# A change to a kernel

A Trainium2 kernel in raw Bass. Each change is traced through the code before it is run; then its result is given, and at the end why.

## The inputs

From the reference program:

~~~python
kernel_name = 'mk_gps_d1_gnn_r8_305a37'
~~~

The reference program's inputs, by name, type and shape:

~~~text
x: float32 [12500, 256]
src: int32 [200000]
dst: int32 [200000]
L0_gnn_weight: float32 [256, 256]
L0_gnn_attn_l: float32 [4, 64]
L0_gnn_attn_r: float32 [4, 64]
L0_mix_Wq: float32 [256, 256]
L0_mix_Wk: float32 [256, 256]
L0_mix_Wv: float32 [256, 256]
L0_mix_Wm: float32 [256, 256]
L0_mix_W1: float32 [512, 512]
L0_mix_W2: float32 [512, 256]
L0_mix_g1: float32 [256]
L0_mix_b1: float32 [256]
L0_mix_g2: float32 [256]
L0_mix_b2: float32 [256]
L0_ffn_sW1: float32 [256, 256]
L0_ffn_sb1: float32 [256]
L0_ffn_sW2: float32 [256, 128]
L0_ffn_sb2: float32 [128]
L0_ffn_sW3: float32 [128, 256]
L0_ffn_sb3: float32 [256]
L0_ffn_eW1: float32 [4, 256, 128]
L0_ffn_eb1: float32 [4, 128]
L0_ffn_eW2: float32 [4, 128, 64]
L0_ffn_eb2: float32 [4, 64]
L0_ffn_eW3: float32 [4, 64, 256]
L0_ffn_eb3: float32 [4, 256]
L0_ffn_gW: float32 [256, 4]
L0_ffn_gb: float32 [4]
~~~

## The kernel

This version passes the check below. Parts that the changes do not touch are left out, as marked.

~~~python
import math
from contextlib import ExitStack
import concourse.bass as bass
from concourse import mybir
F32 = mybir.dt.float32
F32R = mybir.dt.float32r
I32 = mybir.dt.int32
ALU = mybir.AluOpType
ACT = mybir.ActivationFunctionType
AXX = mybir.AxisListType.X
N_NODES = 12500
C = 256
HEADS, HEAD_CH = 4, 64
MIX_HEADS, MIX_CH = 8, 32
EXPERTS, TOPK = 4, 2
LN_EPS, ATT_EPS = 1e-5, 1e-6
P = 128
R = 128
T = 4
GR = R * T
NG = -(-N_NODES // GR)
LAST_T = 2
LAST_R = (N_NODES - (NG - 1) * GR) // LAST_T
LAST_AT = (NG - 1) * GR
CK = C // P
BANK = 512
LINE, HALF_LINE = 64, 32
MOVING, HELD = 0, 1
XT_W = C + HEADS
XA_W = XT_W + HEADS
KX_W = C + 2
XA_PITCH = KX_PITCH = 288
QUAD = 32
PARTS = (0, 8, 16)
E1_BANKS, Q_BANK, MT2_BANK = (4, 6, 7, 1), 2, 2
LAST_E1, LAST_OUT, S2_BANK = (6, 2, 3, 4), (6, 7, 2, 3), 7
END_E1, END_OUT, END_LOGITS, END_LOGITS_AT = (1, 5, 3, 6), (0, 1), 4, 2 * P
W_AT, W_TOTAL = {}, 0
for _name, _chunks, _cols in (("Wq", 2, 256), ("W1", 4, 512), ("W2", 4, 256), ("sW1", 2, 256), ("sW2", 2, 128),
                              ("sW3", 1, 256), ("eW1", 8, 128), ("eW3", 2, 256)):
    W_AT[_name] = (W_TOTAL, _cols)
    W_TOTAL += _chunks * _cols
SEMAPHORES = (
    "base", "den", "den_rows", "dx", "e1_mm", "e1_relu", "e2_hi", "e2_lo", "e2_mm", "e2_relu", "e2g",
    "g_hi", "g_split", "gate_rows", "gates", "gath0", "gath1", "gb", "gnn", "gw", "h_lo", "h_mm", "h_relu", "hb_mm", "ident", "lg", "lg_mm", "lt_mm",
    "idx0", "idx1", "k_exp", "kden", "k_hi", "k_mm", "k_split", "kf", "kvT", "kv_mm", "kx", "kxT", "kxs", "kxt_mm", "mT",
    "mT_hi", "m_mm", "m_norm", "masks", "mt", "mv_m", "mv_x1", "mv_y", "mv_z", "out", "out_mm", "p1_act",
# ... lines 48 to 54 stand in the diff
def gps_layer(nc, A):
    ctx = ExitStack()
    with ctx:
        used = [0]
        def sb(name, shape, dt=F32, stack=ctx, side=None):
            lines = -(-4 * math.prod(shape[1:]) // LINE)
            if side is not None and used[0] % 2 != side:
                stack.enter_context(nc.sbuf_tensor(name + "_side", [P, LINE // 4], F32))
                used[0] += 1
            made = stack.enter_context(nc.sbuf_tensor(name, shape, dt))
            if -(-4 * math.prod(shape[1:]) // HALF_LINE) % 2:
                stack.enter_context(nc.sbuf_tensor(name + "_fill", [P, HALF_LINE // 4], F32))
            used[0] += lines
            return made
        S = {name: ctx.enter_context(nc.semaphore("s_" + name)) for name in SEMAPHORES}
        def tiles(g):
            return LAST_T if isinstance(g, int) and g == NG - 1 else T
        def nodes(g):
            return LAST_R if isinstance(g, int) and g == NG - 1 else R
        def pair_of(pair, t):
            return (2 * pair, 2 * pair + 1) if t == T else (pair,)
        def xn_done(groups):
            return T * (NG - 1) + LAST_T if isinstance(groups, int) and groups == NG else T * groups
        def due(count):
            return not isinstance(count, int) or count > 0
        table_xt = nc.dram_tensor("table_xt", [N_NODES, XT_W], F32)
        table_al = nc.dram_tensor("table_al", [N_NODES, HEADS], F32)
        def rows_of_groups(ap):
            return (ap[0:LAST_AT].rearrange("(g p j) n -> g p (j n)", p=R, j=T),
                    ap[LAST_AT:N_NODES].rearrange("(p j) n -> p (j n)", j=LAST_T))
        def group_of(rows, g):
            return rows[1] if nodes(g) == LAST_R else rows[0][g]
        xt_rows, al_rows = rows_of_groups(table_xt.ap()), rows_of_groups(table_al.ap())
        xT_hi_rows = nc.dram_tensor("xT_hi_table", [NG, P, CK * GR], F32).ap()
        xT_lo_rows = nc.dram_tensor("xT_lo_table", [NG, P, CK * GR], F32).ap()
        rn_rows = nc.dram_tensor("rn_table", [NG, R, 2 * T], F32).ap()
        x_rows, out_rows = rows_of_groups(A["x"]), rows_of_groups(A["out"])
        def flat(t):
            return t[:].rearrange("p j n -> p (j n)")
# ... lines 94 to 113 left out
        neg_half = sb("neg_half", [R, T])
        eps = sb("eps", [R, T])
        scale_rows = sb("scale_rows", [R, T, QUAD])
        rn1 = [sb(f"rn1_{n}", [R, 2, T]) for n in range(2)]
        rn2 = [sb(f"rn2_{n}", [R, 2, T]) for n in range(2)]
        xb = [sb(f"xb{n}", [R, T, C]) for n in range(2)]
        bn = [sb(f"bn_{n}", [R, T, 6]) for n in "xmyz"]
        mv = [sb(f"mv_{n}", [R, T, 2]) for n in "xmyzv"]
        rs = [sb(f"rs_{n}", [R, T]) for n in "xmyzv"]
        nm = [sb(f"nm_{n}", [R, T]) for n in "xmyzv"]
        veps = [sb(f"veps_{n}", [R, T]) for n in "xmyzv"]
        nmean = [sb(f"nmean_{n}", [R, T]) for n in "xmyzv"]
        LX, LM, LY, LZ = (0, 4), 1, 2, 3
        for n in range(2):
            nm[LX[n]] = rn1[n][:, 1, :]
        ctx0, before_ctx0 = ExitStack(), used[0]
        wk_raw = sb("wk_raw", [P, CK, C], stack=ctx0)
# ... lines 131 to 148 left out
        x1T_hi = [sb(f"x1T_hi{n}", [P, CK, GR], F32R, stack=ctx1, side=HELD) for n in range(2)]
# ... lines 150 to 160 left out
        xn1 = [sb(f"xn1_{n}", [R, T, C], stack=ctx1) for n in range(2)]
        xr_hi = [sb(f"xr_hi{n}", [R, T, KX_PITCH], F32R, stack=ctx1, side=MOVING) for n in range(2)]
# ... lines 163 to 175 left out
        xmid = [sb(f"xmid{n}", [R, T, C]) for n in range(2)]
# ... lines 177 to 234 left out
                step(i, i % 2)
        def dma16(v, par):
            return 16 * (v // 2 + 1) if isinstance(v, int) else 8 * (v - par) + 16
        def in_two(dma, out, in_, sem, rows=R):
            at = (rows - 1) // 16 * 16
            dma.dma_start(out[0:at], in_[0:at]).then_inc(S[sem], 16)
            dma.dma_start(out[at:rows], in_[at:rows]).then_inc(S[sem], 16)
        def load_idx(sp, v, par):
            n, t = nodes(v), tiles(v)
            for k, of in enumerate((src_rows, dst_rows)):
                sp.dma_start(idx[par][0:n, k, 0:t], group_of(of, v)).then_inc(S[f"idx{par}"], 16)
        def wr(name, chunks):
            at, cols = W_AT[name]
            return w_raw[:, at:at + chunks * cols].rearrange("p (c n) -> p c n", c=chunks)
        def rows_of(name):
            return A[name].rearrange("(c p) n -> p c n", p=P)
        def column(name):
            return A[name].rearrange("(c p) -> p c", p=P)
        plain_parts = [(0, W_AT["W1"][0] + 2 * 512), (W_AT["sW1"][0], W_AT["eW1"][0] + 2 * 128),
                       (W_AT["eW1"][0] + 2 * 128, W_TOTAL)]
        def leave_phase1(eng):
            eng.wait_ge(S["p1_pe"], 1)
            eng.wait_ge(S["p1_act"], 1)
            eng.wait_ge(S["p1_dve"], 1)
            eng.wait_ge(S["p1_pool"], 1)
        @block.sync
        def _(sp):
            def load_x(v, par, prefix):
                in_two(sp, flat(xb[par])[:, 0:tiles(v) * C], group_of(x_rows, v), f"{prefix}{par}", nodes(v))
            def store_xT(v, par):
                sp.wait_ge(S["x1T"], v + 1)
                sp.dma_start(xT_hi_rows[v], flat(x1T_hi[par]).bitcast(F32)).then_inc(S[f"xo{par}"], 16)
                sp.dma_start(xT_lo_rows[v], flat(x1T_lo[par]).bitcast(F32)).then_inc(S[f"xo{par}"], 16)
                in_two(sp, rn_rows[v], flat(rn1[par]), f"xo{par}")
            def load_xT(v, par):
                sp.dma_start(flat(xT_hi[par]).bitcast(F32), xT_hi_rows[v]).then_inc(S[f"xl{par}"], 16)
                sp.dma_start(flat(xT_lo[par]).bitcast(F32), xT_lo_rows[v]).then_inc(S[f"xl{par}"], 16)
            def load_rn(v, par):
                in_two(sp, flat(rn2[par]), rn_rows[v], f"y{par}")
# ... lines 274 to 281 stand in the diff
            sp.dma_start(attn_bc[:, 1, :], A["L0_gnn_attn_l"].rearrange("h d -> (h d)").partition_broadcast(P)).then_inc(
                S["w_first"], 16)
            sp.wait_ge(S["xn1"], T)
            load_x(2, 0, "x")
            def load(to, of):
                sp.dma_start(to, of, allow_slow_non_contiguous=True).then_inc(S["w_later"], 16)
            def load_weights(v):
                if v == 2:
                    load(wr("Wq", 2), rows_of("L0_mix_Wq"))
                elif v == 3:
                    load(wr("W1", 4)[:, 0:2, :], rows_of("L0_mix_W1")[:, 0:2, :])
                elif v == 4:
                    load(wr("W1", 4)[:, 2:4, :], rows_of("L0_mix_W1")[:, 2:4, :])
                elif v == 5:
                    load(wr("W2", 4), rows_of("L0_mix_W2"))
                elif v == 6:
                    load(wr("sW1", 2), rows_of("L0_ffn_sW1"))
                    load(wr("sW2", 2), rows_of("L0_ffn_sW2"))
                elif v == 7:
                    load(wr("sW3", 1), rows_of("L0_ffn_sW3"))
                    load(wr("eW3", 2), A["L0_ffn_eW3"].rearrange("e g n -> (e g) n").rearrange(
                        "(q p) n -> p q n", p=P))
                elif v == 8:
                    load(wr("eW1", 8), A["L0_ffn_eW1"].rearrange("e (c p) n -> p (e c) n", p=P))
                elif v == 9:
                    load(wv[:], rows_of("L0_mix_Wv"))
                    load(gw_raw[:], rows_of("L0_ffn_gW"))
                elif v == 10:
                    load(wm[:], rows_of("L0_mix_Wm"))
                    load(g1_col[:], column("L0_mix_g1"))
                elif v == 11:
                    load(b1_col[:], column("L0_mix_b1"))
                    load(s1_bias[:], column("L0_ffn_sb1"))
                    load(s2_bias[:], column("L0_ffn_sb2"))
                elif v == 12:
                    load(e1_bias[:], A["L0_ffn_eb1"].rearrange("e p -> p e"))
                    load(e2_bias[:], A["L0_ffn_eb2"].rearrange("e g -> (e g)").rearrange("(q p) -> p q", p=P))
                elif v == 13:
                    load(g2_bc[:], A["L0_mix_g2"].partition_broadcast(R))
# ... lines 321 to 328 left out
            def phase1(v, par):
                if not isinstance(v, int) or v + 3 < NG:
                    sp.wait_ge(S["xn1"], xn_done(v + 2))
                    load_x(v + 3, 1 - par, "x")
                elif v + 2 <= NG:
                    sp.wait_ge(S["xn1"], xn_done(v + 2))
                    load_x((v + 3) % 2, (v + 3) % 2, "y")
                    load_idx(sp, (v + 3) % 2, (v + 3) % 2)
                if isinstance(v, int) and v == NG - 3:
                    sp.wait_ge(S["xo0"], 4 * dma16(NG - 3, 0))
                    load_xT(0, 0)
                    load_rn(0, 0)
                if isinstance(v, int) and v == NG - 2:
                    sp.wait_ge(S["xo1"], 4 * dma16(NG - 2, 1))
# ... lines 343 to 354 left out
            sp.wait_ge(S["xo0"], 4 * dma16(NG - 1, 0))
            sp.wait_ge(S["xo1"], 4 * dma16(NG - 2, 1))
# ... lines 357 to 361 left out
            def phase2(i, par, a=True, c=True, more=True, next_xT=True):
                if next_xT:
                    sp.wait_ge(S["xT_free"], i)
# ... lines 365 to 368 left out
                if c:
                    if due(i - 1):
                        sp.wait_ge(S["out"], i - 1)
                    in_two(sp, out_rows[0][i - 2], flat(xmid[par]), f"st{par}")
# ... lines 373 to 378 left out
            sp.wait_ge(S["xT_free"], 1)
# ... lines 380 to 391 left out
            for pair in range(2):
                cols = slice(pair * C, (pair + 1) * C)
                sp.wait_ge(S["t_out"], pair + 1)
                in_two(sp, out_rows[1][:, cols], flat(xmid[0])[:, cols], "st0", LAST_R)
# ... lines 396 to 398 left out
        def _(pe):
            def transposes(src, b, done, norm=None, before=0, t=T):
# ... lines 401 to 406 left out
                last.then_inc(S[done], 1)
            def tile(t, c, j):
                return t[:, c, j * R:(j + 1) * R]
            def p1_transpose(v, par):
                if due(v):
                    pe.wait_ge(S["x1T"], v)
                transposes(xn1[par], 0, "x1t", "xn1", T * v, tiles(v))
            def p1_k(v, par):
                pe.wait_ge(S["x1T"], v + 1)
# ... lines 416 to 418 left out
                for j in range(t):
                    for c in range(CK):
                        last = split_mm(pe, rowt(2, j, t), (tile(x1T_hi[par], c, j), tile(x1T_lo[par], c, j)),
                                        (wk_hi[:, c, :], wk_lo[:, c, :]), c == 0, c == CK - 1)
                last.then_inc(S["k_mm"], 1)
            def p1_table(v, par, pair):
                if due(2 * v + pair):
                    pe.wait_ge(S["xts"], 2 * v + pair)
                for j in pair_of(pair, tiles(v)):
                    for c in range(CK):
                        last = split_mm(pe, psum[0:R, 4 + j % 2, 0:XA_W],
                                        (tile(x1T_hi[par], c, j), tile(x1T_lo[par], c, j)),
                                        (wx_hi[:, c, 0:XA_W], wx_lo[:, c, 0:XA_W]), c == 0, c == CK - 1)
                last.then_inc(S["xt_mm"], 1)
            def p1_kx(v, par, pair, first=False, last=False):
                if pair == 0:
                    pe.wait_ge(S["k_split"], v + 1)
                    pe.wait_ge(S["x_split"], v + 1)
                n, t = nodes(v), tiles(v)
                for j in pair_of(pair, t):
                    for q in range(CK):
                        part = slice(q * P, (q + 1) * P)
                        end = split_mm(pe, psum[:, 6 + q, 0:KX_W], (k_hi[par][0:n, j, part], k_lo[par][0:n, j, part]),
                                       (xr_hi[par][0:n, j, 0:KX_W], xr_lo[par][0:n, j, 0:KX_W]),
# ... lines 443 to 485 left out
            def w1_part(half, o, b, x, t=T):
                for c in range(CK):
                    k = 2 * half + c
# ... lines 489 to 492 left out
            def first_k(half):
                for j in (2 * half, 2 * half + 1):
                    for c in range(CK):
                        last = split_mm(pe, rowt(2, j), (tile(x1T_hi[0], c, j), tile(x1T_lo[0], c, j)),
# ... lines 497 to 499 left out
            for half, done in enumerate(("x1t_first", "x1t")):
                for j in range(2):
                    pe.wait_ge(S["xn1"], 2 * half + j + 1)
                    for c in range(CK):
                        last = pe.transpose(psum[:, 4 * half + c, j * R:(j + 1) * R],
                                            xn1[0][:, 2 * half + j, c * P:(c + 1) * P], ident[0:R, 0:R])
                last.then_inc(S[done], 1)
            pe.wait_ge(S["wk_split"], 1)
            pe.wait_ge(S["x1T_first"], 1)
            first_k(0)
            pe.wait_ge(S["x1T"], 1)
            first_k(1).then_inc(S["k_mm"], 1)
            p1_transpose(1, 1)
            pe.wait_ge(S["w_split1"], 1)
# ... lines 514 to 574 left out
            def phase2(i, par, second=False):
# ... lines 576 to 581 left out
                w1_part(0, 3, 7, xT_old).then_inc(S["xT_free"], 1)
# ... lines 583 to 720 left out
            def end_turn():
# ... lines 722 to 742 left out
                for q, done in enumerate(("t_e2", "e2_lo")):
                    pe.wait_ge(S[done], 1 if q == 0 else i - 1)
# ... lines 745 to 754 left out
            def turn1():
# ... lines 756 to 759 left out
                w1_part(0, 3, 7, xT0).then_inc(S["xT_free"], 1)
# ... lines 761 to 783 left out
            last_turn()
            end_turn()
        @block.scalar
        def _(act):
            def normalize(out, src, which, done, t=T):
                for j in range(t):
                    act.activation(out[:, j, :], src(j), ACT.Identity, bias=nm[which][:, j:j + 1],
                                   scale=rs[which][:, j:j + 1]).then_inc(S[done], 1)
            def p1_norm(v, par):
                act.wait_ge(S["rs_x1"], v + 1)
                if due(v - 1):
                    act.wait_ge(S["x1t"], v - 1)
                if due(v - 1):
                    act.wait_ge(S["x_split"], v - 1)
                normalize(xn1[par], lambda j: xb[par][:, j, :], LX[par], "xn1", tiles(v))
            def p1_copyT(v, par):
                act.wait_ge(S["x1t"], v + 1)
                if due(2 * (v - 1)):
                    act.wait_ge(S["xt_mm"], 2 * (v - 1))
                if due(4 * dma16(v - 2, par)):
                    act.wait_ge(S[f"xo{par}"], 4 * dma16(v - 2, par))
                t = tiles(v)
                act.activation(x1T_hi[par][:, :, 0:t * R], colT(0, 2, t), ACT.Copy).then_inc(S["x1T_hi"], 1)
            def phase1(v, par, more=2):
                act.wait_ge(S["k_mm"], v + 1)
                if due(v - 1):
                    act.wait_ge(S["k_split"], v - 1)
                t = tiles(v)
                act.activation(kf[par][:, 0:t, :], rows4(2, t), ACT.Exp).then_inc(S["k_exp"], 1)
                if more >= 1:
                    p1_copyT(v + 1, 1 - par)
                for pair in range(2):
                    act.wait_ge(S["xt_mm"], 2 * v + pair + 1)
                    if pair == 0:
                        if due(4 * dma16(v - 2, par)):
                            act.wait_ge(S[f"tab{par}"], 4 * dma16(v - 2, par))
                    to = slice(2 * pair, 2 * pair + 2) if t == T else slice(pair, pair + 1)
                    of = slice(4, 6) if t == T else slice(4 + pair, 5 + pair)
                    act.activation(als[par][:, to, :], psum[0:R, of, XT_W:XA_W], ACT.Copy)
# ... lines 823 to 829 stand in the diff
                               ACT.Copy).then_inc(S[done], 1)
            p1_norm(1, 1)
            phase1(0, 0)
            phase1(1, 1)
            steps(act, phase1, 2, NG - 3)
            act.wait_ge(S["w_later"], 16 * LATER_LOADS)
            for v in range(NG - 3, NG):
                phase1(v, v % 2, more=NG - 1 - v)
                if v == NG - 2:
                    act.wait_ge(S["w2_mean"], 1)
                    for k in range(4):
                        act.activation(wslice(w_hi, "W2", k), wslice(w_raw, "W2", k), ACT.Identity,
                                       bias=w2_nmean[:, k:k + 1])
                if v == NG - 1:
                    for c in range(CK):
                        act.activation(wslice(w_hi, "W1", 2 + c), wslice(w_raw, "W1", 2 + c), ACT.Identity,
                                       scale=g1_col[:, c:c + 1])
                lo, hi = plain_parts[v - (NG - 3)]
                act.activation(w_hi[:, lo:hi], w_raw[:, lo:hi], ACT.Copy).then_inc(S["w_hi"], 1)
            def p2_exp(i):
                act.wait_ge(S["q_min"], i + 1)
                n = tiles(i) * R
                act.activation(qf[:, :, 0:n], qf[:, :, 0:n], ACT.Exp).then_inc(S["q_exp"], 1)
            p2_exp(0)
            act.wait_ge(S["kxt_mm"], 1)
            act.activation(kxT[:], psum[:, 4:6, 0:C], ACT.Copy).then_inc(S["kxT"], 1)
            act.wait_ge(S["p1_pe"], 1)
            act.activation(g_hi[:], psum[:, 5, :].rearrange("p (q n) -> p q n", q=CK),
                           ACT.Copy).then_inc(S["g_hi"], 1)
            act.drain().then_inc(S["p1_act"], 1)
            def relu_split(out, hi, b, bias, count, mm, done, t=T):
                if due(count):
                    act.wait_ge(S[mm], count)
                act.activation(out[:, 0:t * R], colT(b, t=t), ACT.Relu, bias=bias)
                act.activation(hi[:, 0:t * R], colT(b, t=t), ACT.Relu, bias=bias).then_inc(S[done], 1)
            def copy_scales(i, t=T):
                act.wait_ge(S["scale_t"], i - 1)
                for j in range(t):
# ... lines 868 to 870 left out
            def expert(i, e, bank, t=T):
                act.wait_ge(S["e1_mm"], 4 * (i - 2) + e + 1)
                act.activation(e1[:, e, 0:t * R], colT(bank, t=t), ACT.Relu,
                               bias=e1_bias[:, e:e + 1]).then_inc(S["e1_relu"], 1)
            def soft_exp(i, a, c):
                act.wait_ge(S["soft_sub"], i + 1)
                part = slice(0 if c else 1, 2 if a else 1)
                act.activation(soft_e[:, part, :, :], soft[:, part, :, :], ACT.Exp).then_inc(S["soft_exp"], 1)
            def phase2(i, par, second=False):
# ... lines 880 to 884 left out
                def z_rows():
# ... lines 886 to 888 left out
                    normalize(row_z, lambda j: xmid[par][:, j, :], LZ, "z_norm")
# ... lines 890 to 946 left out
            def second_shared(i, bank=S2_BANK, t=T):
                act.wait_ge(S["s2_mm"], i - 1)
                n = t * R
                act.activation(relu[2][:, 0, 0:n], colT(bank, t=t), ACT.Relu,
                               bias=s2_bias[:, 0:1]).then_inc(S["s2_out"], 1)
                act.drain()
                act.activation(s2_hi[:, 0:n], relu[2][:, 0, 0:n], ACT.Copy).then_inc(S["s2_relu"], 1)
            def second_experts(i, t=T):
                n = t * R
                for q in range(2):
                    act.wait_ge(S["e2_mm"], 2 * (i - 2) + q + 1)
                    act.activation(relu[0][:, q, 0:n], colT(2 + q, t=t), ACT.Relu,
                                   bias=e2_bias[:, q:q + 1]).then_inc(S["e2_relu"], 1)
# ... lines 960 to 962 left out
            def last_turn():
# ... lines 964 to 968 left out
                normalize(row_z, lambda j: xmid[par][:, j, :], LZ, "z_norm")
# ... lines 970 to 994 left out
            def end_turn():
# ... lines 996 to 998 left out
                normalize(row_z, lambda j: xmid[par][:, j, :], LZ, "z_norm", t)
# ... lines 1000 to 1049 left out
        def _(dve):
            tt, ts, stt = dve.tensor_tensor, dve.tensor_scalar, dve.scalar_tensor_tensor
            def stats(which, tiles, src):
                for j in tiles:
                    dve.bn_stats(bn[which % 4][:, j, :], src(j))
            def aggregate(which, done):
                dve.drain()
                for j in range(T):
                    last = dve.bn_aggr(mv[which][:, j, :], bn[which % 4][:, j, :])
                last.then_inc(S[done], 1)
            def p1_stats(v, par):
                dve.drain()
                if due(2 * dma16(v, par)):
                    dve.wait_ge(S[f"x{par}"], 2 * dma16(v, par))
                if due(v - 1):
                    dve.wait_ge(S["rs_x1"], v - 1)
                stats(LX[par], range(tiles(v)), lambda j: xb[par][:, j, :])
                aggregate(LX[par], "mv_x1")
            def p1_lowT(v, par):
                dve.wait_ge(S["x1T_hi"], v + 1)
                t = tiles(v)
                now = slice(0, t * R)
                tt(x1T_lo[par][:, :, now], colT(0, 2, t), x1T_hi[par][:, :, now], ALU.subtract).then_inc(S["x1T"], 1)
            def phase1(v, par, more=2):
                if due(v - 1):
                    dve.wait_ge(S["kx"], v - 1)
                t = tiles(v)
                dve.wait_ge(S["xn1"], xn_done(v + 1))
                if isinstance(v, int) and v < 2:
                    dve.wait_ge(S["xr_ones"], 1)
                dve.tensor_copy(xr_hi[par][:, 0:t, 0:C], xn1[par][:, 0:t, :]).then_inc(S["xr_hi"], 1)
                if more >= 2:
                    p1_stats(v + 2, par)
                dve.wait_ge(S["k_exp"], v + 1)
                k = kf[par][:, 0:t, :]
                ts(k, k, 1.0, None, ALU.min)
                dve.drain()
                stt(k, rows4(2, t), 1.0, k, ALU.add, ALU.max).then_inc(S["kf"], 1)
                if more >= 1:
                    p1_lowT(v + 1, 1 - par)
                dve.drain()
# ... lines 1091 to 1100 stand in the diff
            tt(wk_lo[:], wk_raw[:], wk_hi[:], ALU.subtract).then_inc(S["wk_split"], 1)
            for half, (of, done) in enumerate((("x1T_hi_first", "x1T_first"), ("x1T_hi", "x1T"))):
# ... lines 1103 to 1108 stand in the diff
                   attn_bc[:, s, :].unsqueeze(1).broadcast_to([P, CK, C]), ALU.mult)
            dve.drain()
            for s in range(2):
                dve.reduce_sum(wx_raw[:, :, C + HEADS * s:C + HEADS * (s + 1)],
                               attn_prod[:, s, :, :].rearrange("p c (h d) -> p c h d", h=HEADS), AXX)
            dve.drain()
            dve.tensor_copy(wx_hi[:, :, 0:XA_W], wx_raw[:])
            dve.drain()
            tt(wx_lo[:, :, 0:XA_W], wx_raw[:], wx_hi[:, :, 0:XA_W], ALU.subtract).then_inc(S["w_split1"], 1)
            phase1(0, 0)
            phase1(1, 1)
            steps(dve, phase1, 2, NG - 3)
            w2 = w_raw[:, W_AT["W2"][0]:W_AT["W2"][0] + 4 * C].rearrange("p (k n) -> p k n", k=4)
            per = MIX_HEADS // CK
            def small_constants():
                dve.memset(head_mask[:], 0.0)
                dve.drain()
                for h in range(P // MIX_CH):
                    dve.memset(head_mask[h * MIX_CH:(h + 1) * MIX_CH, h * MIX_CH:(h + 1) * MIX_CH], 1.0)
                dve.wait_ge(S["w_later"], 16 * LATER_LOADS)
                for e in range(EXPERTS):
                    hi, lo = PARTS[0] + e, PARTS[1] + e
                    tt(gate_sel[:, e // 2, e % 2 * HEAD_CH:(e % 2 + 1) * HEAD_CH],
                       ident[:, hi:hi + 1].broadcast_to([P, HEAD_CH]),
                       ident[:, lo:lo + 1].broadcast_to([P, HEAD_CH]), ALU.add)
                dve.reduce_sum(low_rows[:, 0:QUAD], ident[:].rearrange("p (j r) -> p r j", r=QUAD), AXX)
                dve.reduce_sum(third[:], ident[:, PARTS[2]:PARTS[2] + 8], AXX)
                dve.tensor_copy(ob_hi[0:QUAD, :], ob_raw[0:QUAD, :])
                dve.wait_ge(S["zeroed"], 1)
                dve.tensor_copy(gate_w[:, :, 0:EXPERTS], gw_raw[:])
                dve.drain()
                ts(third[:], third[:], -1.0, None, ALU.mult)
                dve.reduce_sum(w2_nmean[:], w2, AXX)
                for q in range(CK):
                    at = [d + q * per for d in (0, MIX_HEADS)]
                    tt(den_sel[:, q, :].rearrange("p (h n) -> p h n", h=per),
                       low_rows[:, at[0]:at[0] + per].unsqueeze(2).broadcast_to([P, per, MIX_CH]),
                       low_rows[:, at[1]:at[1] + per].unsqueeze(2).broadcast_to([P, per, MIX_CH]), ALU.add)
                dve.reduce_sum(low_rows[:, QUAD:QUAD + 1], low_rows[:, MIX_HEADS:2 * MIX_HEADS], AXX)
                dve.drain()
                ts(low_rows[:, QUAD:QUAD + 1], low_rows[:, QUAD:QUAD + 1], -1.0, None, ALU.mult)
                ts(w2_nmean[:], w2_nmean[:], -1.0 / C, None, ALU.mult).then_inc(S["w2_mean"], 1)
                stt(out_bias[0:QUAD, :], ob_hi[0:QUAD, :], third[0:QUAD, :], ob_raw[0:QUAD, :], ALU.mult, ALU.add)
            def second_parts(n):
# ... lines 1153 to 1155 left out
                if n == 1:
                    for k in range(4):
                        stt(wslice(w_lo, "W2", k), wslice(w_raw, "W2", k), w2_nmean[:, k:k + 1],
                            wslice(w_hi, "W2", k), ALU.add, ALU.subtract)
# ... lines 1160 to 1165 left out
            def feature_high(i, bank=6):
# ... lines 1167 to 1169 left out
                stt(now, colT(bank, 2, t), 0.0, now, ALU.max, ALU.add).then_inc(S["q"], 1)
# ... lines 1171 to 1178 left out
            for c in range(CK):
                stt(wslice(w_lo, "W1", 2 + c), wslice(w_raw, "W1", 2 + c), g1_col[:, c:c + 1],
                    wslice(w_hi, "W1", 2 + c), ALU.mult, ALU.subtract)
# ... lines 1182 to 1187 left out
            for q in range(CK):
                at = kden[:, q, :].rearrange("p (d n) -> p d n", n=MIX_HEADS)[:, :, q * per:(q + 1) * per]
                last = ts(at, head_mask[:, 0:P:MIX_CH].unsqueeze(1).broadcast_to([P, QUAD // MIX_HEADS, per]),
                          kx[:, q, C:C + 1], None, ALU.mult)
# ... lines 1192 to 1194 left out
            def soft_chain_in(i, par, a, c, bank=5, at=0):
                if a:
                    dve.wait_ge(S[f"gath{par}"], 8 * dma16(i, par))
                    tt(soft[:, 1, :, :], ag[par][:], xg[par][:, :, C:C + HEADS], ALU.add)
                    dve.drain()
                if c:
                    dve.wait_ge(S["lt_mm"], i - 1)
                    rows = psum[0:R, bank, at:at + P].rearrange("p (j n) -> p j n", j=T)
                    tt(soft[:, 0, :, :], rows[:, :, 0:EXPERTS],
                       gb_bc[:].unsqueeze(1).broadcast_to([R, T, EXPERTS]), ALU.add)
                if a:
                    stt(soft[:, 1, :, :], soft[:, 1, :, :], 0.01, soft[:, 1, :, :], ALU.mult, ALU.max)
# ... lines 1207 to 1214 left out
            def soft_chain_out(i, a, c):
# ... lines 1216 to 1221 left out
                last = tt(s, s, m.unsqueeze(3).broadcast_to(s.shape), ALU.mult)
# ... lines 1223 to 1225 left out
            def compare(i):
                g = soft[:, 0, :, :]
                for n, op in enumerate((ALU.is_ge, ALU.is_gt)):
# ... lines 1229 to 1232 left out
                tt(cm, cm, beats[:].rearrange("p e n j -> p (e n j)").unsqueeze(1).broadcast_to(
                    [R, T, 2 * EXPERTS * EXPERTS]), ALU.mult)
                dve.drain()
                dve.reduce_sum(rank[:], cmpb[:].rearrange("p t e n j -> p t e (n j)"), AXX)
            def top_weights(i):
# ... lines 1238 to 1242 left out
                stt(top_e[:], rank[:], float(TOPK), top_e[:], ALU.is_lt, ALU.mult)
# ... lines 1244 to 1248 left out
                tt(top_e[:], top_e[:], top_s[:].unsqueeze(2).broadcast_to([R, T, EXPERTS]), ALU.mult)
# ... lines 1250 to 1256 left out
            def one_over_den(i, bank=6):
                dve.wait_ge(S["den"], i + 1)
                t = tiles(i)
                rows = slice(0, t * QUAD)
                rden = psum[rows, bank, P:P + R]
                ts(rden, psum[rows, bank, 0:R], ATT_EPS, None, ALU.add)
# ... lines 1263 to 1267 left out
                for j in range(t):
                    part = slice(j * QUAD, (j + 1) * QUAD)
                    last = stt(rdenT[part, j * R:(j + 1) * R], rden_hi[part, 0:R], low_rows[part, QUAD:QUAD + 1],
                               psum[part, bank, P:P + R], ALU.mult, ALU.add)
                last.then_inc(S["den_rows"], 1)
            def y_stats_end(i, t=T):
# ... lines 1274 to 1276 left out
                aggregate(LY, "mv_y")
            def residual(v, par, tiles, signal=True):
# ... lines 1279 to 1281 left out
                for j in tiles:
                    last = stt(base[:, j, :], xb[par][:, j, :], rn2[par][:, 0, j:j + 1], b2_bc[:], ALU.mult, ALU.add)
                if T - 1 in tiles and signal:
                    last.then_inc(S["t"], 1)
            def graph_layer(v, par):
# ... lines 1287 to 1289 left out
                for h in range(HEADS):
                    for j in range(tiles(v)):
                        part = xg[par][:, j, h * HEAD_CH:(h + 1) * HEAD_CH]
                        al = soft_e[:, 1, j, h:h + 1]
                        if h == 0:
                            last = ts(gnn[:, j, :], part, al, rn2[par][:, 1, j:j + 1], ALU.mult, ALU.add)
                        else:
                            last = stt(gnn[:, j, :], part, al, gnn[:, j, :], ALU.mult, ALU.add)
# ... lines 1298 to 1300 left out
            def phase2(i, par, a=True, b=True, c=True, more=True, second=False):
# ... lines 1302 to 1319 left out
                if second:
# ... lines 1321 to 1323 left out
                    tt(bv, bv, gnn[:].unsqueeze(2).broadcast_to([R, T, HEADS, HEAD_CH]), ALU.add).then_inc(S["base"], 1)
# ... lines 1325 to 1334 left out
                if b and c and not second:
# ... lines 1336 to 1338 left out
                    tt(bv, bv, gnn[:].unsqueeze(2).broadcast_to([R, T, HEADS, HEAD_CH]), ALU.add).then_inc(S["base"], 1)
# ... lines 1340 to 1347 left out
                if a:
                    t = tiles(i)
                    now = slice(0, t * R)
                    for q in range(CK):
                        dve.wait_ge(S["dx"], 2 * i + q + 1)
                        tt(qf[:, q, now], qf[:, q, now], colT(6 + q, t=t), ALU.mult).then_inc(S["q_den"], 1)
# ... lines 1354 to 1359 left out
                if c:
# ... lines 1361 to 1364 left out
                    for q in range(2):
                        tt(relu[0][:, q, :], relu[0][:, q, :], colT(4 + q), ALU.mult).then_inc(S["e2g"], 1)
                if a:
# ... lines 1368 to 1372 left out
                    aggregate(LM, "mv_m")
# ... lines 1374 to 1379 left out
                if b:
# ... lines 1381 to 1384 left out
                    for j in range(T):
                        last = stt(xmid[1 - par][:, j, :], rowt(0, j), rs[LY][:, j:j + 1], g2_bc[:],
                                   ALU.mult, ALU.mult)
# ... lines 1388 to 1391 left out
                    tt(xmid[1 - par][:], xmid[1 - par][:], base[:], ALU.add).then_inc(S["xmid"], 1)
# ... lines 1393 to 1395 left out
                    stats(LZ, range(T), lambda j: xmid[1 - par][:, j, :])
                    aggregate(LZ, "mv_z")
# ... lines 1398 to 1401 left out
                if c:
                    if due(i - 1):
                        dve.wait_ge(S["out_mm"], i - 1)
                    tt(xmid[par][:], xmid[par][:], rows4(2), ALU.add).then_inc(S["out"], 1)
            def gated(i, t=T):
                now = slice(0, t * R)
                dve.wait_ge(S["gb"], i - 1)
                for q in range(2):
                    dve.wait_ge(S["e2_relu"], 2 * (i - 2) + q + 1)
                    tt(relu[0][:, q, now], relu[0][:, q, now], colT(4 + q, t=t), ALU.mult).then_inc(S["e2g"], 1)
# ... lines 1412 to 1415 left out
            def s2_low(i, t=T):
                now = slice(0, t * R)
                dve.wait_ge(S["s2_relu"], i - 1)
                tt(s2_lo[:, now], relu[2][:, 0, now], s2_hi[:, now], ALU.subtract).then_inc(S["t_s2"], 1)
            def z_low(i, t=T):
                now = slice(0, t * R)
                dve.wait_ge(S["z_hi"], i - 1)
                tt(z_lo[:, :, now], colT(0, 2, t), z_hi[:, :, now], ALU.subtract).then_inc(S["zT"], 1)
            def last_turn():
                i, par, t = NG, NG % 2, LAST_T
                now = slice(0, t * R)
                to = xmid[1 - par]
# ... lines 1428 to 1435 left out
                tt(bv, bv, gnn[:].unsqueeze(2).broadcast_to([R, T, HEADS, HEAD_CH]), ALU.add)
# ... lines 1437 to 1449 left out
                for j in range(t):
                    last = stt(to[:, j, :], rowt(0, j, t), rs[LY][:, j:j + 1], g2_bc[:], ALU.mult, ALU.mult)
                last.then_inc(S["y"], 1)
                dve.drain()
                tt(to[:, 0:t, :], to[:, 0:t, :], base[:, 0:t, :], ALU.add)
# ... lines 1455 to 1457 left out
                aggregate(LZ, "mv_z")
                s2_low(i)
                gated(i)
            def end_turn():
                i, par, t = NG + 1, (NG + 1) % 2, LAST_T
                now = slice(0, t * R)
# ... lines 1464 to 1468 left out
                for pair in range(2):
                    at, b = xmid[1 - par][:, 2 * pair:2 * pair + 2, :], LAST_OUT[2 * pair]
                    last = tt(at, at, psum[0:R, b:b + 2, 0:C], ALU.add)
# ... lines 1472 to 1478 left out
                for q in range(2):
                    dve.wait_ge(S["e2_relu"], 2 * (i - 2) + q + 1)
                    tt(relu[0][:, q, now], relu[0][:, q, now], colT(4 + q, t=t), ALU.mult).then_inc(S["e2g"], 1)
                for q, done in enumerate(("t_e2", "e2_lo")):
                    dve.wait_ge(S["e2_hi"], 2 * (i - 2) + q + 1)
                    tt(h_lo[:, q, now], relu[0][:, q, now], h_hi[:, q, now], ALU.subtract).then_inc(S[done], 1)
                for j in range(t):
                    at = xmid[par][:, j, :]
                    dve.wait_ge(S["out_mm"], i - 2 + j + 1)
                    tt(at, at, psum[0:R, END_OUT[j], 0:C], ALU.add).then_inc(S["t_out"], 1)
            def over_den(i, bank):
                for q in range(CK):
                    dve.wait_ge(S["dx"], 2 * i + q + 1)
                    tt(qf[:, q, :], qf[:, q, :], colT(bank + q), ALU.mult).then_inc(S["q_den"], 1)
# ... lines 1493 to 1497 left out
            def message_stats(i):
# ... lines 1499 to 1503 left out
                aggregate(LM, "mv_m")
            def turn0():
                dve.wait_ge(S["kv_mm"], 1)
                for q in range(CK):
                    last = tt(kvT[:, q, :], psum[:, 1, q * P:(q + 1) * P], head_mask[:], ALU.mult)
# ... lines 1509 to 1520 left out
            def turn1():
# ... lines 1522 to 1536 left out
                tt(bv, bv, gnn[:].unsqueeze(2).broadcast_to([R, T, HEADS, HEAD_CH]), ALU.add).then_inc(S["base"], 1)
# ... lines 1538 to 1541 left out
                for j in range(T):
                    last = stt(xmid[0][:, j, :], rowt(0, j), rs[LY][:, j:j + 1], g2_bc[:], ALU.mult, ALU.mult)
                last.then_inc(S["y"], 1)
                dve.drain()
                tt(xmid[0][:], xmid[0][:], base[:], ALU.add).then_inc(S["xmid"], 1)
                dve.drain()
                stats(LZ, range(T), lambda j: xmid[0][:, j, :])
                aggregate(LZ, "mv_z")
                feature_low(2, Q_BANK)
                soft_chain_in(1, 1, True, False)
                dve.memset(scaleT[:].bitcast(F32), 0.0)
                feature_high(2, Q_BANK)
                soft_chain_out(1, True, False)
            one_over_den(0)
            turn0()
            turn1()
            dve.wait_ge(S["masks"], 1)
            dve.wait_ge(S["gw"], 16)
            phase2(2, 0, second=True)
            steps(dve, phase2, 3, NG - 1)
            phase2(NG - 1, (NG - 1) % 2, more=False)
            last_turn()
            end_turn()
        @block.gpsimd
        def _(pool):
            ptt, pts = pool.tensor_tensor, pool.tensor_scalar
            def rstd(which, mvs, count, done, plus_one=None):
                if due(count):
                    pool.wait_ge(S[mvs], count)
                ptt(veps[which][:], mv[which][:, :, 1], eps[:], ALU.add)
                pts(nmean[which][:], mv[which][:, :, 0], -1.0, None, ALU.mult)
                pool.drain()
                ptt(rs[which][:], veps[which][:], neg_half[:], ALU.pow)
                pool.drain()
                if plus_one is not None:
                    pts(plus_one, rs[which][:], 1.0, None, ALU.add)
                ptt(nm[which][:], nmean[which][:], rs[which][:], ALU.mult).then_inc(S[done], 1)
            pool.memset(ident[:], 0.0)
            pool.memset(neg_half[:], -0.5)
            pool.memset(eps[:], LN_EPS)
# ... lines 1582 to 1588 stand in the diff
            for n in range(2):
                pool.memset(xr_hi[n][:, :, C:C + 1].bitcast(F32), 1.0)
                pool.memset(xr_hi[n][:, :, C + 1:C + 2].bitcast(F32), 0.0)
                last = pool.memset(xr_lo[n][:, :, C:C + 2].bitcast(F32), 0.0)
            last.then_inc(S["xr_ones"], 1)
            def p1_rstd(v, par):
                if due(T * (v - 1)):
                    pool.wait_ge(S["xn1"], T * (v - 1))
                if due(4 * dma16(v - 2, par)):
                    pool.wait_ge(S[f"xo{par}"], 4 * dma16(v - 2, par))
                rstd(LX[par], "mv_x1", v + 1, "rs_x1", plus_one=rn1[par][:, 0, :])
            def phase1(v, par, more=True):
                pool.wait_ge(S["xr_hi"], v + 1)
                if due(v - 1):
                    pool.wait_ge(S["kx"], v - 1)
                ptt(xr_lo[par][:, :, 0:C], xn1[par][:], xr_hi[par][:, :, 0:C], ALU.subtract).then_inc(S["x_split"], 1)
                if more:
                    p1_rstd(v + 2, par)
                pool.wait_ge(S["k_hi"], v + 1)
                ptt(k_lo[par][:], kf[par][:], k_hi[par][:], ALU.subtract).then_inc(S["k_split"], 1)
            p1_rstd(1, 1)
            phase1(0, 0)
            pool.memset(beats[:], 1.0)
            pool.memset(scale_rows[:], 0.0)
            pool.drain()
            for at in (PARTS[0], PARTS[2]):
                pool.memset(scale_rows[:, :, at + EXPERTS:at + EXPERTS + 1], 1.0)
            for n, sign in ((0, 1), (1, -1)):
                last = pool.affine_select(out=beats[:, :, n, :], in_=beats[:, :, n, :], compare_op=ALU.is_gt, fill=0.0,
                                          base=0, pattern=[[sign, EXPERTS], [-sign, EXPERTS]], channel_multiplier=0)
            last.then_inc(S["masks"], 1)
            phase1(1, 1)
            steps(pool, phase1, 2, NG - 3)
            for v in range(NG - 3, NG):
                phase1(v, v % 2, more=v + 2 < NG)
            pool.drain().then_inc(S["p1_pool"], 1)
            def gathers(par, tiles):
                for j in tiles:
# ... lines 1627 to 1630 left out
            def low(out, src, hi, done):
                ptt(out, src, hi, ALU.subtract).then_inc(S[done], 1)
            def phase2(i, par, a=True, b=True, c=True, more=True):
# ... lines 1634 to 1650 left out
                if b:
                    if due(i - 1):
                        pool.wait_ge(S["y"], i - 1)
                    rstd(LY, "mv_y", i, "rs_y")
                if a:
                    if due(T * i):
                        pool.wait_ge(S["m_norm"], T * i)
                    rstd(LM, "mv_m", i + 1, "rs_m")
                if b:
                    if due(T * (i - 1)):
                        pool.wait_ge(S["z_norm"], T * (i - 1))
                    rstd(LZ, "mv_z", i, "rs_z")
            def last_turn():
                i, now = NG, slice(0, LAST_T * R)
# ... lines 1665 to 1667 left out
                rstd(LY, "mv_y", i, "rs_y")
                pool.wait_ge(S["z_norm"], T * (i - 1))
                rstd(LZ, "mv_z", i, "rs_z")
            def turn0():
# ... lines 1672 to 1677 left out
                rstd(LM, "mv_m", 1, "rs_m")
                gathers(1, (2, 3))
                pool.drain()
            def turn1():
# ... lines 1682 to 1685 left out
                rstd(LM, "mv_m", 2, "rs_m")
                rstd(LY, "mv_y", 1, "rs_y")
                rstd(LZ, "mv_z", 1, "rs_z")
# ... lines 1689 to 1697 left out
_INS = ["x", "src", "dst", "L0_gnn_weight", "L0_gnn_attn_l", "L0_gnn_attn_r", "L0_mix_Wq", "L0_mix_Wk", "L0_mix_Wv",
# ... lines 1699 to 1715 left out
~~~

## The check

Each version is built for the chip and then run in the instruction-level simulator with its race detector on. The run must end, and the outputs must be finite and agree with the reference within bounds. A version can fail by a data race, a semaphore race, a deadlock, NaN or inf, wrong values, a read of memory that it has not written, or a refusal by the build. The simulator fills memory that was never written with NaN and refuses most reads of bytes that still belong to an earlier tile. The race detector takes semaphore waits and drains, with what follows from them, as order. Queue order serves between TensorE's matmuls and transposes, except in the row-tile case below; on another engine it does not order a compute instruction's write after an earlier compute instruction's read, whatever the distance. It also counts as data races, when nothing orders them, two engines on one PSUM bank and 32-partition quadrant, reads included; two matmuls from different row tiles of one tiling mode into one bank and quadrant; and two Pool instructions in which different Q7 cores both read or both write the same 16 partitions, the cores being counted from each operand's start partition. A wait on an engine's compute instruction covers its earlier compute instructions. Most reads of SBUF or PSUM bytes last written under another tensor's name are refused, padding included.

## Change 1, to the kernel above

~~~diff
--- before.py
+++ after.py
@@ -48,7 +48,7 @@
     "p1_dve", "p1_pe", "p1_pool", "q", "q_den", "q_exp", "q_min", "q_mm", "qz", "qz_hi", "rs_m", "rs_x1", "rs_y",
     "rs_z", "s1_lo", "s1_mm", "s1_relu", "s2_lo", "s2_mm", "s2_out", "s2_relu", "scaleT", "scale_t", "soft_exp", "soft_sub",
     "st0", "st1", "t", "tab0", "tab1", "tables", "top_exp", "w2", "w2_mean", "w_first", "w_hi", "w_later", "w_lo",
-    "w_split1", "wk", "wk_split", "xT_free", "xl0", "xl1", "xo0", "xo1", "x0", "x1", "x1T", "x1T_hi", "x1t", "x_split", "x_first", "x1t_first", "x1T_first", "x1T_hi_first", "xmid", "xn1", "xr_hi",
+    "w_split1", "wk", "wk_split", "xT_free", "xl0", "xl1", "xo0", "xo1", "x0", "x1", "x1T", "x1T_hi", "x1t", "x_split", "x_first", "rs_first", "mv_first", "x1t_first", "x1T_first", "x1T_hi_first", "xmid", "xn1", "xr_hi",
     "xr_ones", "t_e2", "t_out", "t_s1", "t_s2", "xt_mm", "xts", "y", "y0", "y1", "zT", "zf", "z_hi", "z_norm", "zeroed", "zt",
 )
 FIRST_LOADS, LATER_LOADS = 3, 27
@@ -274,8 +274,8 @@
             for half, sem in enumerate(("x_first", "x0")):
                 cols = slice(2 * half * C, 2 * (half + 1) * C)
                 in_two(sp, flat(xb[0])[:, cols], group_of(x_rows, 0)[:, cols], sem)
+            sp.dma_start(wk_raw[:], rows_of("L0_mix_Wk")).then_inc(S["wk"], 16)
             load_x(1, 1, "x")
-            sp.dma_start(wk_raw[:], rows_of("L0_mix_Wk")).then_inc(S["wk"], 16)
             sp.dma_start(wx_raw[:, :, 0:C], rows_of("L0_gnn_weight")).then_inc(S["w_first"], 16)
             sp.dma_start(attn_bc[:, 0, :], A["L0_gnn_attn_r"].rearrange("h d -> (h d)").partition_broadcast(P)).then_inc(
                 S["w_first"], 16)
@@ -823,7 +823,11 @@
                     act.activation(xts[par][:, to, :], psum[0:R, of, 0:XT_W], ACT.Copy).then_inc(S["xts"], 1)
                 if more >= 2:
                     p1_norm(v + 2, par)
-            p1_norm(0, 0)
+            for half, ready in enumerate(("rs_first", "rs_x1")):
+                act.wait_ge(S[ready], 1)
+                for j in (2 * half, 2 * half + 1):
+                    act.activation(xn1[0][:, j, :], xb[0][:, j, :], ACT.Identity, bias=nm[LX[0]][:, j:j + 1],
+                                   scale=rs[LX[0]][:, j:j + 1]).then_inc(S["xn1"], 1)
             for half, (of, done) in enumerate((("x1t_first", "x1T_hi_first"), ("x1t", "x1T_hi"))):
                 act.wait_ge(S[of], 1)
                 act.activation(x1T_hi[0][:, :, 2 * half * R:2 * (half + 1) * R], colT(4 * half, 2, 2),
@@ -1091,10 +1095,16 @@
                 dve.tensor_copy(k_hi[par][:, 0:t, :], k).then_inc(S["k_hi"], 1)
             dve.wait_ge(S["x_first"], 32)
             stats(LX[0], (0, 1), lambda j: xb[0][:, j, :])
+            dve.drain()
+            for j in (0, 1):
+                last = dve.bn_aggr(mv[LX[0]][:, j, :], bn[LX[0] % 4][:, j, :])
+            last.then_inc(S["mv_first"], 1)
             dve.wait_ge(S["x0"], 32)
             stats(LX[0], (2, 3), lambda j: xb[0][:, j, :])
-            aggregate(LX[0], "mv_x1")
-            p1_stats(1, 1)
+            dve.drain()
+            for j in (2, 3):
+                last = dve.bn_aggr(mv[LX[0]][:, j, :], bn[LX[0] % 4][:, j, :])
+            last.then_inc(S["mv_x1"], 1)
             dve.wait_ge(S["wk"], 16)
             dve.tensor_copy(wk_hi[:], wk_raw[:])
             dve.drain()
@@ -1103,6 +1113,7 @@
                 part = slice(2 * half * R, 2 * (half + 1) * R)
                 dve.wait_ge(S[of], 1)
                 tt(x1T_lo[0][:, :, part], colT(4 * half, 2, 2), x1T_hi[0][:, :, part], ALU.subtract).then_inc(S[done], 1)
+            p1_stats(1, 1)
             dve.wait_ge(S["w_first"], 16 * FIRST_LOADS)
             for s in range(2):
                 tt(attn_prod[:, s, :, :], wx_raw[:, :, 0:C],
@@ -1582,7 +1593,16 @@
             pool.drain()
             pool.affine_select(out=ident[:], in_=ident[:], compare_op=ALU.not_equal, fill=1.0, base=0,
                                pattern=[[-1, P]], channel_multiplier=1).then_inc(S["ident"], 1)
-            rstd(LX[0], "mv_x1", 1, "rs_x1", plus_one=rn1[0][:, 0, :])
+            for half, (of, done) in enumerate((("mv_first", "rs_first"), ("mv_x1", "rs_x1"))):
+                two = slice(2 * half, 2 * half + 2)
+                pool.wait_ge(S[of], 1)
+                ptt(veps[LX[0]][:, two], mv[LX[0]][:, two, 1], eps[:, two], ALU.add)
+                pts(nmean[LX[0]][:, two], mv[LX[0]][:, two, 0], -1.0, None, ALU.mult)
+                pool.drain()
+                ptt(rs[LX[0]][:, two], veps[LX[0]][:, two], neg_half[:, two], ALU.pow)
+                pool.drain()
+                pts(rn1[0][:, 0, two], rs[LX[0]][:, two], 1.0, None, ALU.add)
+                ptt(nm[LX[0]][:, two], nmean[LX[0]][:, two], rs[LX[0]][:, two], ALU.mult).then_inc(S[done], 1)
             pool.memset(gate_w[:], 0.0)
             pool.memset(ob_raw[0:QUAD, :], 0.0)
             pool.memset(out_bias[:].bitcast(F32), 0.0).then_inc(S["zeroed"], 1)
~~~

### Trace

1. The diff, in order.
 - `SEMAPHORES` gains `"rs_first"` and `"mv_first"`.
 - SP: the `wk_raw` DMA (sem `wk`) moves ahead of `load_x(1, 1, "x")` (`xb[1]`, sem `x1`).
 - ACT: `p1_norm(0, 0)` becomes two halves of two tiles, waiting on `rs_first` then `rs_x1`; it touches `xn1[0]`, `xb[0]`, `rs[0]`, `nm[0]` and sem `xn1`.
 - DVE: one `aggregate` over four tiles becomes two of two tiles, over `bn[0]` and `mv[0]`, with sems `mv_first` and `mv_x1`. `p1_stats(1, 1)` leaves this place.
 - DVE: `p1_stats(1, 1)` returns after the two `x1T_lo[0]` subtractions.
 - Pool: `rstd` for group 0 becomes two column halves, `two` = 0:2 and 2:4, over `veps`, `nmean`, `rs`, `rn1[0]` and `nm`.

2. Semaphore names. Both new names are made by the comprehension over `SEMAPHORES`. The list holds 132 names, below the 256 semaphores on the core that the Trainium skill gives in its overview, of which some are reserved. Each new name has one increment and one waiter with threshold 1, so no second increment can meet either wait.

3. SP. Order is now x_first (32), x0 (32), wk (16), x1 (32), then the three `w_first` loads. None of these depends on the others, and the destinations `wk_raw` and `xb[1]` differ. DVE waits `wk` at 16 and `x1` at `2 * dma16(1, 1)` = 2·16·1 = 32. `load_x(2, 0, "x")` still waits `xn1` >= 4. Swapping the two issues leaves every count intact.

4. DVE, first half. `stats(LX[0], (0, 1), ...)` writes `bn[0][:, 0:2]`, `dve.drain()` follows, and `bn_aggr` for j = 0, 1 reads it into `mv[0][:, 0:2]`; the last increments `mv_first`. Is `bn` or `mv` overwritten by the next pair? `stats(..., (2, 3), ...)` writes `bn[0][:, 2:4]`, which no earlier `bn_aggr` reads, and then a drain precedes the aggregates into `mv[0][:, 2:4]`. The bytes are disjoint, and each read after write has a drain. `mv_x1` becomes 1 once, as before.

5. `bn` sharing. `LX = (0, 4)` and `4 % 4` is 0, so group 1 writes the same `bn[0]` that group 0's aggregates read. Could the moved `p1_stats(1, 1)` overwrite it early? Its first line is `dve.drain()`, so the write follows the aggregates. Then `p1_stats(2, 0)` inside `phase1(0, 0)` rewrites `bn[0]` after group 1's aggregate, again with its own opening drain. Closed on both sides.

6. Pool, first half. `pool.wait_ge(S[of], 1)` with `mv_first` covers both `bn_aggr` results, since a wait on an engine's compute instruction covers its earlier compute instructions. `veps` and `nmean` are written, drain, `pow` writes `rs[:, 0:2]`, drain, then `rn1[0][:, 0, 0:2]` and `nm[0][:, 0:2]`. `eps` and `neg_half` were memset before the `pool.drain()` that precedes the `affine_select`. The trip for 2:4 writes other columns of every buffer, so no write meets a read of trip one. `nm[0]` is the slice `rn1[0][:, 1, :]`, distinct from `rn1[0][:, 0, two]`. All operands are SBUF and start at partition 0, so each Q7 core keeps its own partitions; the GPSIMD page of the Trainium skill warns only about a different core's partitions. The drains stand between dependent steps anyway.

7. ACT. Half 0 waits `rs_first` >= 1 and reads columns j = 0, 1 of `nm` and `rs`, and `xb[0][:, 0:2]`. Is `xb[0]` landed? DVE waited `x_first` 32 before `mv_first`, Pool waited `mv_first` before `rs_first`; the chain orders it. Half 1 waits `rs_x1` >= 1, whose chain passes through `x0` >= 32. Four increments of `xn1` give 4, matching PE's `2 * half + j + 1` = 1, 2, 3, 4. PE's use of `ident` also holds: the `affine_select` precedes `rs_first` on Pool, so xn1 = 1 implies it.

8. Writers that come later. `p1_rstd(2, 0)` rewrites `rs[0]` and `nm[0]`; it waits `xn1` >= 4·1 = 4, so all four ACT reads are finished. `p1_stats(2, 0)` rewrites `mv[0]` after `rs_x1` >= 1, the second Pool half, which covers the first. `load_x(2, 0)` overwrites `xb[0]` after xn1 = 4: ACT's reads are done, and DVE's `bn_stats` reads precede `mv_x1`, which precedes `rs_x1`. `store_xT(0, 0)` reads `rn1[0]` after `x1T` >= 1, and that follows `x1T_hi`, issued by ACT after its `rs_x1` wait. Both halves are covered.

9. Could moving `p1_stats(1, 1)` close a cycle? DVE now needs before it: `wk` (DMA only), `x1T_hi_first` and `x1T_hi`. ACT gives these after `x1t_first` and `x1t`; PE gives those after xn1 = 2 and 4; ACT gives xn1 after `rs_first` and `rs_x1`; Pool gives those after `mv_first` and `mv_x1` = 1, both already issued by DVE. Pool's next blocking wait is `p1_rstd(1, 1)` on `mv_x1` >= 2, and nothing in the chain needs anything after it. ACT's `p1_norm(1, 1)` waits `rs_x1` >= 2 only after both copies. PE's `p1_transpose(1, 1)` needs `x1T` >= 1, incremented before the move's target. For `p1_rstd(1, 1)`, `T * 0` and `dma16(-1, 1)` = 0 give no further waits. No cycle.

10. Consumers of group 1. After `p1_stats(1, 1)` `mv_x1` is 2, Pool raises `rs_x1` to 2, ACT raises `xn1` to 8, and SP's `load_x(3, 1)` waits `xn_done(2)` = 8. DVE goes on to `w_first` 48 and `w_split1`, fed by SP loads issued ahead of its `xn1` wait. A middle trip v = 10 uses the unchanged bodies and the same counts; the last group v = 24 does too, as each semaphore leaves the prologue with its old total.

11. Did the old place of `p1_stats(1, 1)` supply a drain that `wk_hi` needs? `tensor_copy(wk_hi)` reads DMA data under its own wait, and a drain stands between it and `wk_lo`. The first `x1T_lo` subtractions write two disjoint column ranges. After the move, `attn_prod` shares no buffer with the statistics.

12. Weighing. The riskiest new access is the reuse of `bn[0]` by group 1 behind group 0's split aggregates, closed by the `dve.drain()` opening `p1_stats`. Next is ACT's early read of `rs[0]` and `nm[0]`, closed by `rs_first` on the Pool's last write of that half. Printed lines give no fault; omitted setup lines are not altered by the diff. The forecast is a pass.

Verdict before the run: it passes the check (chance of passing: 93 in 100).

### Result

The version passed the check. It also gave the right result on a Trainium2 chip.

## Why change 1 passed

A near version failed with a data race:

~~~text
RaceCondition: Single-core race (core 0)
READ(rn1_0) without proper synchronization with prior op WRITE(rn1_0) which is Pool instruction #18, but this READ is only synchronized with Pool instructions through #17. The current op is SDMA packets on HWDGE queue of SP (qSPDynamicHW) engines 0,1,2,3,4,5,6,7,8,9,10,11,12,13,14,15 (#14 on engine 0).
Prior Instruction I-5536 :  PL TensorScalarPtr out=[dt.float32@rn1_0_set:[[8, 128], [1, 4]]] in=[dt.float32@rs_x_set:[[4, 128], [1, 4]], 1] op0=AluOpType.add reverse0=False op1=AluOpType.bypass reverse1=False apply_transpose=False is_tensor_scalar_addr=False is_scalar_tensor_tensor=False is_tensor_tensor_scan=False negate_second_output=False 
[cut]
~~~

From that version to this one:

~~~diff
--- before.py
+++ after.py
@@ -1602,6 +1602,6 @@
                 ptt(rs[LX[0]][:, two], veps[LX[0]][:, two], neg_half[:, two], ALU.pow)
                 pool.drain()
+                pts(rn1[0][:, 0, two], rs[LX[0]][:, two], 1.0, None, ALU.add)
                 ptt(nm[LX[0]][:, two], nmean[LX[0]][:, two], rs[LX[0]][:, two], ALU.mult).then_inc(S[done], 1)
-            pts(rn1[0][:, 0, :], rs[LX[0]][:], 1.0, None, ALU.add)
             pool.memset(gate_w[:], 0.0)
             pool.memset(ob_raw[0:QUAD, :], 0.0)
~~~

The fragile place is `pts(rn1[0][:, 0, two], rs[LX[0]][:, two], 1.0, None, ALU.add)`. It writes the half of `rn1_0` that no semaphore of its own announces, while `in_two(sp, rn_rows[v], flat(rn1[par]), f"xo{par}")` sends the whole tile to DRAM. In `store_xT` SP waits only for `sp.wait_ge(S["x1T"], v + 1)`. That wait leads back through DVE's subtraction, ACT's `x1T_hi` copy and ACT's own wait on `rs_x1` to Pool's `ptt(nm...)...then_inc(S[done], 1)`. The check's rule that a wait on an engine's compute instruction covers its earlier compute instructions therefore protects `pts` only when it stands before that increment, as it does here in both halves.

In the near version one four-column `pts` stood after the loop, behind the `rs_x1` increment. The message shows exactly that: a Pool TensorScalarPtr with add, out `[[8, 128], [1, 4]]`, is Pool #18, and the SP queue's read is synchronized only through #17. #17 is likely the last `ptt(nm...)`. The message names the queue and tile but not the source line; the reader is likely group 0's `rn_rows` store. Later reuse holds too: `p1_rstd(2, 0)` waits for `xn1` at 4 before it rewrites `rs` and `nm`, and DVE's opening `drain` separates the two users of `bn[0]`.

The trace in hindsight. The forecast was right. Step 8 decided it: it took the `rn1[0]` store from `x1T` back to ACT's `rs_x1` wait, which covers both halves, the chain the near version's message shows broken. Step 12 ranked the reuse of `bn[0]` as riskiest instead, a ranking and not a false fact. The recounts agree: `xn1` reaches 4 and then 8, `x1` reaches 32, `dma16(-1, 1)` is 0, and the last group is 24. The pass settles, for the simulator, the doubts about a cycle and about early rewrites in steps 5, 8 and 9; the reported chip run also gave the right result.

To carry over. When a Pool helper is split into halves, check that each unannounced side output, here `rn1`, is still written before the increment from which its DMA reader's wait chain starts.
